# A change to a kernel

A Trainium2 kernel in raw Bass. Each change is traced through the code before it is run; then its result is given, and at the end why.

## The inputs

From the reference program:

~~~python
kernel_name = 'mk_gps_d1_gnn_r8_c3a2b9'
~~~

The reference program's inputs, by name, type and shape:

~~~text
x: float32 [384, 1024]
src: int32 [6144]
dst: int32 [6144]
edge_type_5: int32 [6144]
L0_gnn_edge_type_weights: float32 [4]
L0_gnn_wq: float32 [1024, 1024]
L0_gnn_bq: float32 [1024]
L0_gnn_wk: float32 [1024, 1024]
L0_gnn_bk: float32 [1024]
L0_gnn_wv: float32 [1024, 1024]
L0_gnn_bv: float32 [1024]
L0_gnn_wiq: float32 [1024, 1024]
L0_gnn_biq: float32 [1024]
L0_gnn_wik: float32 [1024, 1024]
L0_gnn_bik: float32 [1024]
L0_gnn_wiv: float32 [1024, 1024]
L0_gnn_biv: float32 [1024]
L0_gnn_wo: float32 [1024, 1024]
L0_gnn_bo: float32 [1024]
L0_mix_Wq: float32 [1024, 1024]
L0_mix_Wk: float32 [1024, 1024]
L0_mix_Wv: float32 [1024, 1024]
L0_mix_Wo: float32 [1024, 1024]
L0_mix_Wf: float32 [256, 64]
L0_ffn_Wr: float32 [1024, 8]
L0_ffn_br: float32 [8]
L0_ffn_W1: float32 [8, 1024, 2048]
L0_ffn_b1: float32 [8, 2048]
L0_ffn_W2: float32 [8, 2048, 1024]
L0_ffn_b2: float32 [8, 1024]
~~~

## The kernel

This version passes the check below. Parts that the changes do not touch are left out, as marked.

~~~python
from contextlib import ExitStack
import concourse.bass as bass
from concourse import mybir
F32 = mybir.dt.float32
F32R = mybir.dt.float32r
BF16 = mybir.dt.bfloat16
I32 = mybir.dt.int32
U32 = mybir.dt.uint32
ALU = mybir.AluOpType
ACT = mybir.ActivationFunctionType
AX = mybir.AxisListType
P = 128
N = 384
NT = N // P
DM = 1024
KT = DM // P
H = 16
HD = DM // H
FD = 256
E = 6144
EB = 3
ET = E // P // EB
NE = 8
DF = 2048
FT = DF // P
SLOTS = P
ROUNDS = -(-N // SLOTS)
MORE = 1 + (ROUNDS - 1) * NE
EPS = 1e-5
NEG = -1e30
SCALE = HD ** -0.5
PIECE = KT * P
UNIT = 2 * PIECE
RAW = 4
TURN = 2 * RAW
SPLIT = 4
AHEAD = 3
BANKS = 4
TURNS = 11
C = N
LAYER_PIECES = TURNS * TURN
PAIRS = TURN
T_V, V2, T_Q, Q2, T_K, K2, OUT = (PAIRS + 2 * TURN + i * TURN for i in range(7))
WIDE = {k for first, count in ((0, 4), (V2, 4), (OUT, 8)) for k in range(first, first + 2 * count, 2)}
EDGE_AT = [T_V + 6, T_V + 7, *range(V2, T_Q, 2), *range(T_Q, T_K + 2)]
EDGE_SLOT = {k: s for s, k in enumerate(EDGE_AT)}
UNITS = 16
F_TURNS = UNITS // RAW
F_PIECES = 2 * UNITS
FIRST2 = 4
MIX_AT = FIRST2 + 1
WO = OUT + TURN
UP = 3
EDGE_STEPS = 26
MASK_STEPS = 14
PRE = 4
def build(nc, x, edges, etw, bias, wall, wf, wr, br, wffn, bffn, yrows, out):
    rows = yrows
    y_dram = nc.dram_tensor("y_rows", (NE * C, DM), F32, kind="Internal").ap()
    b_dram = nc.dram_tensor("b_dram", (3, NE * 3 * KT, P), BF16, kind="Internal").ap()
    with ExitStack() as ctx:
        def sb(name, shape, dt=F32):
            return ctx.enter_context(nc.sbuf_tensor(name, shape, dt))
        def sem(name):
            return ctx.enter_context(nc.semaphore(name))
        bank = [ctx.enter_context(nc.psum_tensor(f"bank{i}", [P, 512], F32)) for i in range(2 * BANKS)]
        raw = sb("raw", [P, RAW, UNIT])
# ... lines 68 to 110 left out
        hi_ring = [whi[:, i:i + 2, :].rearrange("p a n -> p (a n)") for i in (0, 2)] + [a_all[:, i * UNIT:(i + 1) * UNIT] for i in (0, 1)]
        lo_ring = [wlo[:, i:i + 2, :].rearrange("p a n -> p (a n)") for i in (0, 2)] + [m[:, 2 * UNIT:3 * UNIT] for m in (a_all, t_all)]
# ... lines 113 to 163 left out
        raw_in = [sem(f"raw_in{i}") for i in range(RAW)]
        consts = sem("consts")
        hi_done = sem("hi_done")
        lo_done = sem("lo_done")
# ... lines 168 to 284 left out
        def gp_bank(name, i):
            return bank[BANKS + gp[name, i] % BANKS]
        def gp_take(eng, name, i):
            n = gp[name, i] - BANKS
            if n >= 0:
                eng.wait_ge(gp_act if gp_by[n] == "act" else gp_dve, gp_by[:n + 1].count(gp_by[n]))
        def gp_wait(eng, name, i):
            eng.wait_ge(gp_full, gp[name, i] + 1)
# ... lines 293 to 295 left out
        proj_bank = [bank[3], bank[7]]
        starts = [k for k in range(LAYER_PIECES) if k - 1 not in WIDE]
        fill_start = {h: K2 + FIRST2 + h for h in range(KT - FIRST2)}
        fill_start.update({MIX_AT + 3 * j: OUT + 2 * j for j in range(4)})
        fill_start[H + 1] = WO
        def width(k):
            return 2 if k in WIDE else 1
        def ahead(k):
            before = starts[starts.index(k) - 1] if k else 0
            return [n for n in starts if before < n + width(n) - SPLIT <= k]
        def part(k):
            return raw[:, (k // 2) % RAW, (k % 2) * PIECE:(k % 2 + width(k)) * PIECE]
        def ring(m, k):
            return m[:, k % SPLIT:k % SPLIT + width(k), :].rearrange("p a n -> p (a n)")
        def take(eng, n):
            j = n - (K2 - V2 + 2 * NT)
            if j >= 0:
                if j >= 2:
                    eng.wait_ge(evicted, 4 * KT + j - 1)
            elif n in (0, 1):
                eng.wait_ge(qk_lo, 2 * KT - 1 + n)
            elif n in (2, 3):
                eng.wait_ge(gp_dve, gp_by[:gp["feat", 4 * H - 6 + n] + 1].count("dve"))
            elif n == 6:
                eng.wait_ge(mix_done, H)
            elif n == 7:
                eng.wait_ge(mix_done, H)
            elif n - 4 < KT:
                eng.wait_ge(evicted, n - 4 + 1)
            elif n - 4 < KT + 2 * NT:
                eng.wait_ge(v2_done, n - 4 - KT + 1)
            else:
                eng.wait_ge(evicted, n - 4 - 2 * NT + 1)
        def ring_bank(n):
            j = n - (K2 - V2 + 2 * NT)
            if j >= 0:
                return proj_bank[j % 2]
            return bank[2 + n] if n < 4 else bank[(2 + n) % 4]
        def feature(h, i):
            g, part_ = i % 2, i // 2
            b = gp_bank("feat", 4 * h + i)
            if h % 2:
                return qf[g][:, part_, :], b[:, 0:N]
            if part_ == 0:
                return kf[g][:, 0:2, :], b[:, :].rearrange("p (t f) -> p t f", t=2)
            return kf[g][:, 2, :], b[:, 0:FD]
        def kv_bank(g):
            return bank[0][:, 2 * P * (g % 2):2 * P * (g % 2) + 2 * (HD + 1)]
        block = ctx.enter_context(nc.Block())
        @block.sync
        def _(sp):
            for t in range(NT):
                sp.dma_start(x_tok[:, t, :], x[t]).then_inc(in_x[t], 16)
            def fetch(n):
                sp.wait_ge(lo_done, 2 * n + 2)
                dst = raw[:, n % RAW, :]
                quarter = dst.rearrange("p (j n) -> p j n", j=4)
                k = 2 * n
                if k < PAIRS or V2 <= k < T_Q:
                    first, m = (8, n) if k < PAIRS else (32, n - V2 // 2)
                    for i in range(2):
                        src = wall[first + m // 2 * 2 + i].rearrange("p (f h n) -> p f h n", f=2, h=2)
                        sp.dma_start(quarter[:, 2 * i:2 * i + 2, :], src[:, :, m % 2, :]).then_inc(raw_in[n % RAW], 16)
                elif k < T_V:
                    c = n - PAIRS // 2
                    for i in range(2):
                        sp.dma_start(dst[:, i * PIECE:(i + 1) * PIECE],
                                     wall[4 * i + c // 2][:, c % 2 * PIECE:(c % 2 + 1) * PIECE]).then_inc(raw_in[n % RAW], 16)
                elif k < OUT:
                    first = 28 if k < V2 else 12 + (k - T_Q) // TURN * 4
                    sp.dma_start(dst, wall[first + n % 4]).then_inc(raw_in[n % RAW], 32)
                else:
                    m = n - OUT // 2
                    o = m % 2
                    src = wall[36 + o * 4:40 + o * 4].rearrange("j p (w h n) -> p j w h n", w=2, h=2)
                    sp.dma_start(quarter, src[:, :, 1 - m // 4, m // 2 % 2, :]).then_inc(raw_in[n % RAW], 32)
            fetch(0)
            for dst, src in ((biases[:, :], bias), (wr_sb[:, :, :], wr), (br_sb[:, :], br), (etw_sb[:, :], etw),
                             (wf_sb[0:HD, :], wf), (wf_sb[HD:P, :], wf), (bffn_sb[:, :], bffn.rearrange("p e g -> p (e g)"))):
                sp.dma_start(dst, src).then_inc(in_small, 16)
            sp.wait_ge(consts, 1)
            for n in range(LAYER_PIECES // 2):
                if n:
                    fetch(n)
                z = n - RAW
                if 0 <= z < NE * C // P:
                    sp.dma_start(rows[z * P:(z + 1) * P, :].rearrange("p (a n) -> p a n", a=8),
                                 zero[:, :].rearrange("p (a n) -> p a n", a=1).to_broadcast([P, 8, 128])).then_inc(zeroed, 16)
                elif NE * C // P <= z < NE * C // P + NE:
                    e = z - NE * C // P
                    sp.dma_start(y_dram[e * C + SLOTS:(e + 1) * C, :].rearrange("(p r) (a n) -> p (r a) n", p=P, a=8),
                                 zero[:, :].rearrange("p (a n) -> p a n", a=1).to_broadcast([P, (ROUNDS - 1) * 8, 128])).then_inc(zeroed, 16)
            def unit(g, u, e):
                sp.wait_ge(lo_done, g * F_PIECES + LAYER_PIECES + 2 * u + 2)
                dst = raw[:, u % RAW, :].rearrange("p (j n) -> p j n", j=4)
                if u < 8:
                    for i in range(2):
                        src = wffn[bass.ds(e * UNITS + u // 2 * 2 + i, 1)].rearrange("a p (f h n) -> (a p) f h n", f=2, h=2)
                        sp.dma_start(dst[:, 2 * i:2 * i + 2, :], src[:, :, u % 2, :]).then_inc(raw_in[u % RAW], 16)
                else:
                    src = wffn[bass.ds(e * UNITS + u // 4 * 4, 4)].rearrange("j p (q n) -> p j q n", q=4)
                    sp.dma_start(dst, src[:, :, u % 4, :]).then_inc(raw_in[u % RAW], 32)
            def expert(g, e, e_next, row):
                for u in range(PRE, UNITS):
                    unit(g, u, e)
                    if u == UNITS // 2 and row is not None:
                        sp.wait_ge(x_turned, 2 * g + 2)
                        sp.wait_ge(scattered, 16 * 2 * NT)
                        sp.dma_start(x_slot, rows[bass.ds(row, SLOTS), :]).then_inc(x_in, 16)
                if e_next is not None:
                    for u in range(PRE):
                        unit(g + 1, u, e_next)
            sp.wait_ge(b_out, 32)
            sp.wait_ge(b_zero, 1)
            sp.dma_start(b16[0:3 * NE, :], b_dram.rearrange("n (e g) p -> (n e) (g p)", e=NE)).then_inc(b_in, 16)
            for u in range(PRE):
                unit(0, u, 0)
            with sp.Fori(0, NE - 1) as g:
                expert(g, g, g + 1, (g + 1) * C)
            sp.wait_ge(busy_ready, 4)
            busiest = sp.value_load(extra[0:1, 0:1], min_val=0, max_val=NE - 1)
            more = sp.value_load(over[0:1, 0:1], min_val=0, max_val=1)
            expert(NE - 1, NE - 1, busiest, busiest * C + SLOTS)
            with sp.If(more > 0):
                expert(NE, busiest, 0, SLOTS)
                for r in range(1, ROUNDS):
                    with sp.Fori(0, NE - 1) as e:
                        expert(r * NE + e + 1, e, e + 1, (e + 1) * C + r * SLOTS)
                    if r + 1 < ROUNDS:
                        expert(r * NE + NE, NE - 1, 0, (r + 1) * SLOTS)
                    else:
                        expert(r * NE + NE, NE - 1, busiest, busiest * C + SLOTS)
            expert(more * MORE + NE, busiest, None, None)
            for o in range(2):
                for t in range(NT):
                    sp.wait_ge(fin, NT * o + t + 1)
                    sp.dma_start(out[t][:, o * 512:(o + 1) * 512], x_tok[:, t, o * 512:(o + 1) * 512]).then_inc(stored, 16)
            sp.wait_ge(stored, 16 * 2 * NT)
        @block.gpsimd
        def _(pool):
            pool.memset(zero[:, :], 0.0).then_inc(consts, 1)
            pool.memset(ident[:, :], 0.0).then_inc(consts, 1)
# ... lines 438 to 462 left out
            for n in range(3):
# ... lines 464 to 466 left out
                if n < 2:
                    pool.wait_ge(b_parts, 3 * n + 2)
                    pool.tensor_tensor(b_left, b_left if n else bffn_sb[:, :], b_part[n], ALU.subtract).then_inc(b_parts, 1)
                    pool.wait_ge(b_parts, 3 * n + 3)
            def expert(g, e):
                pool.wait_ge(biased, g + 1)
                pool.tensor_copy(pick[:, :], picks[:, bass.ds(e, 1)].to_broadcast([P, P])).then_inc(pick_ready, 1)
            for h in range(H + 4):
                if h < H:
                    pool.wait_ge(qf_hi, h + 1)
                    pool.tensor_tensor(qf_s[h % 2][:, 1, :, :], qf[h % 2], qf_s[h % 2][:, 0, :, :].bitcast(F32), ALU.subtract).then_inc(qf_lo, 1)
                if h % 2 == 1 and h >= 5:
                    c = (h - 5) // 2
# ... lines 480 to 501 left out
            def split2_lo(c):
                for m in range(2):
                    pool.wait_ge(qk_hi, 2 * KT + 2 * c + m + 1)
                    pool.tensor_tensor(qk2[:, m, 1, :], dense[:, m * KT + c, :], qk2[:, m, 0, :].bitcast(F32), ALU.subtract)\
                        .then_inc(qk_lo, 1)
            def mo_low(kh, n):
                pool.wait_ge(mo_hi, n)
                hi_, lo_ = mo_s[kh]
                pool.tensor_tensor(lo_, moT[:, 4 * kh:4 * kh + 4, :], hi_.bitcast(F32), ALU.subtract).then_inc(mo_lo, 1)
            mo_low(1, 1)
            split2_lo(0)
            for h in range(H + 3):
                if h % 2 == 1 and (h + 1) // 2 < KT:
                    split2_lo((h + 1) // 2)
                if h % 2 == 0 and h >= 4:
                    c = (h - 4) // 2
                    pool.wait_ge(av_hi, c + 1)
                    pool.tensor_tensor(T_lo[:, c, :], norm[:, 1, :], T_hi[:, c, :].bitcast(F32), ALU.subtract).then_inc(av_done, 1)
                if 1 <= h <= H:
                    g = h - 1
                    pool.wait_ge(v_hi, g + 1)
                    pool.tensor_tensor(v_s[:, :, 1, :], v_tok[:, :, g, 0:HD], v_s[:, :, 0, :].bitcast(F32), ALU.subtract).then_inc(v_lo, 1)
                if h == FIRST2:
                    mo_low(0, 2)
# ... lines 526 to 531 left out
            for c in range(2):
                for t in range(NT):
                    pool.indirect_dma_start(out=rows, out_offset=bass.IndirectOffsetOnAxis(ap=posi[:, c, t:t + 1].bitcast(U32), axis=0),
                                            in_=mo_t[:, t, :], in_offset=None).then_inc(scattered, 16)
            pool.wait_ge(busy_ready, 4)
# ... lines 537 to 546 left out
            for t in range(NT):
                for c in range(2):
                    pool.indirect_dma_start(out=yg[2 * t + c], out_offset=None, in_=y_dram,
                                            in_offset=bass.IndirectOffsetOnAxis(ap=posg[:, c, t:t + 1].bitcast(U32), axis=0)).then_inc(got[2 * t + c], 16)
        @block.scalar
        def _(act):
            seq = [0]
            def link(ins):
                seq[0] += 1
                ins.then_inc(act_seq, 1)
                act.wait_ge(act_seq, seq[0])
            def hi(k):
                if k % 2 == 0:
                    act.wait_ge(raw_in[(k // 2) % RAW], (k // TURN + 1) * 32)
                act.wait_ge(used, k + width(k))
                act.activation(ring(whi, k), part(k), ACT.Copy).then_inc(hi_done, width(k))
            def v_out(o):
                for t in range(NT):
                    if t < NT - 1:
                        act.wait_ge(v_full, (NT - 1) * o + t + 1)
                    else:
                        act.wait_ge(used, 4 * o + 4 + SPLIT)
                    act.activation(v_tok[:, t, H // 2 * o:H // 2 * (o + 1), 0:HD],
                                   bank[NT * o + t][:, :].rearrange("p (h d) -> p h d", d=HD), ACT.Copy).then_inc(v_done, 1)
            def qk_high(c, m):
                if c >= 2:
                    act.wait_ge(gp_full, gp["feat", 8 * (c - 2) + 7] + 1)
                act.wait_ge(used, PAIRS + 2 * c + m + 1 + SPLIT)
                act.activation(qk[c % 2][:, m, 0, :], bank[2 + m][:, 0:N], ACT.Copy).then_inc(qk_hi, 1)
            def t_high(first, n, j, b):
                act.wait_ge(used, first + j + 1 + SPLIT)
                act.activation(T_hi[:, j, :], ring_bank(n)[:, 0:N], ACT.Identity,
                               bias=biases[:, b * KT + j:b * KT + j + 1]).then_inc(t_hi_done, 1)
# ... lines 580 to 582 left out
            for i in range(KT):
                gp_wait(act, "xnT", i)
                act.activation(A_hi[:, i, :], gp_bank("xnT", i)[:, 0:N], ACT.Copy).then_inc(hi_copy, 1)
            hi(2)
            act.wait_ge(in_small, 16 * 7)
            act.activation(wf_s[:, 0, :], wf_sb[:, :], ACT.Copy).then_inc(wf_split, 1)
            act.wait_ge(sp_abs, 1)
            link(act.activation(small[:, 40:44], small[:, 36:40], ACT.Exp, scale=-1.0))
# ... lines 591 to 594 left out
            for n in range(3):
                for i in range(2):
                    w = min(P, NE * 3 * KT - i * P)
                    r = 2 * n + i
                    act.activation(b_turn[0:w, n, i, :], bank[3 + r // 4][0:w, r % 4 * P:(r % 4 + 1) * P], ACT.Copy).then_inc(b_copied, 1)
            act.wait_ge(b_copied, 6)
            for i in range(2):
# ... lines 602 to 613 left out
            def kv_high(g):
                own, other = (slice(HD * (p % 2), HD * (p % 2) + HD) for p in (g, g + 1))
                b = kv_bank(g).rearrange("p (f d) -> p f d", f=2)
                act.wait_ge(kv_full, g // 2 * 2 + 2)
                if g >= 2:
                    act.wait_ge(mix_full, g - 1)
                act.activation(kv[g % 2][:, 0, :, own], b[:, :, 0:HD], ACT.Copy)
                act.activation(kv[g % 2][:, 0, :, other], b[:, :, HD:HD + 1].to_broadcast([P, 2, HD]), ACT.Copy).then_inc(kv_hi, 1)
            def features(h):
                if h >= 2 and h % 2 == 0:
                    act.wait_ge(kv_full, h)
                elif h >= 3:
                    act.wait_ge(qf_lo, h - 1)
                for i in range(4):
                    dst, src = feature(h, i)
                    gp_wait(act, "feat", 4 * h + i)
                    act.activation(dst, src, ACT.Relu, scale=-1.0).then_inc(feat_relu, 1)
                    act.wait_ge(feat_relu, 4 * h + i + 1)
                    act.activation(dst, dst, ACT.Exp, scale=-1.0).then_inc(feat_exp, 1)
                if h % 2:
                    act.wait_ge(feat_done, h + 1)
                    if h >= 3:
                        act.wait_ge(mix_full, h - 1)
                    for g in range(2):
                        act.activation(qf_s[g][:, 0, :, :], qf[g], ACT.Copy).then_inc(qf_hi, 1)
            for h in range(H + 2):
                k = PAIRS + 2 + h
# ... lines 641 to 653 left out
            def mo_high(kh):
                act.activation(mo_s[kh][0], moT[:, 4 * kh:4 * kh + 4, :], ACT.Copy).then_inc(mo_hi, 1)
            def split2_hi(c):
                if c >= 1:
                    act.wait_ge(sc_full, NT * 2 * c)
                act.wait_ge(evicted, 4 * KT + c + 1)
                for m in range(2):
                    act.activation(qk2[:, m, 0, :], dense[:, m * KT + c, :], ACT.Copy).then_inc(qk_hi, 1)
            for k in starts:
                if k < PAIRS + 2 + H + 2 or k >= K2 + FIRST2:
                    continue
                for n in ahead(k):
# ... lines 666 to 673 left out
                if k < V2:
                    if k == T_V + 4:
                        act.wait_ge(gp_full, gp["feat", 4 * H - 1] + 1)
                    t_high(T_V, k - T_V, k - T_V, 4)
                elif k < T_Q:
                    o = (k - V2) // 4
                    if (k - V2) % 4 == 2:
                        for t in range(NT):
# ... lines 682 to 687 left out
                            act.activation(v_tok[:, t, H // 2 * o:H // 2 * (o + 1), 0:HD],
                                           ring_bank(KT + NT * o + t)[:, :].rearrange("p (h d) -> p h d", d=HD), ACT.Copy).then_inc(v2_done, 1)
                elif k < Q2:
                    t_high(T_Q, k - V2 + 2 * NT, k - T_Q, 0)
                elif T_K <= k < K2:
                    t_high(T_K, k - V2 + 2 * NT, k - T_K, 2)
            act.wait_ge(biv_ready, 4)
            for h in range(H + 3):
                if 2 <= h < H + 2:
                    g = h - 2
                    act.wait_ge(pt_full, NT * g + NT)
                    act.activation(probT[:, 0, NT - 1, :], pt_bank[NT - 1][:, 0:N], ACT.Copy).then_inc(pt_hi, 1)
                if h % 2 == 1 and (h + 1) // 2 < KT:
                    split2_hi((h + 1) // 2)
                if h == FIRST2:
                    act.wait_ge(used, OUT + SPLIT)
                    mo_high(0)
                for n in ahead(fill_start[h]) if h in fill_start else ():
                    hi(n)
                if h % 2 == 0 and h >= 4:
                    c = (h - 4) // 2
                    act.wait_ge(used, (OUT if c < KT // 2 else OUT + 4) + SPLIT)
                    act.wait_ge(av_sum, 2 * c + 2)
                    act.activation(T_hi[:, c, :], norm[:, 1, :], ACT.Copy).then_inc(av_hi, 1)
                if h < H:
                    for t in range(NT):
                        act.wait_ge(sc_done, NT * h + t + 1)
                        act.activation(prob[h % 2][:, t, :], prob[h % 2][:, t, :], ACT.Exp, scale=-1.0,
                                       bias=small[:, 64 + 16 * (h % 2) + t:65 + 16 * (h % 2) + t],
                                       accum_out=small[:, 68 + 16 * (h % 2) + t:69 + 16 * (h % 2) + t]).then_inc(exp_done, 1)
                if 1 <= h <= H:
                    g = h - 1
                    for t in range(NT - 1):
                        act.wait_ge(pt_full, NT * g + t + 1)
                        act.activation(probT[:, 0, t, :], pt_bank[t][:, 0:N], ACT.Copy).then_inc(pt_hi, 1)
                if 2 <= h < H + 2:
                    g = h - 2
                    act.wait_ge(av_full, g + 1)
                    if g >= 1:
                        act.wait_ge(av_sum, g)
                    act.activation(norm[0:HD, 0, :], av_bank[HD:P, 0:N], ACT.Identity,
                                   bias=biv2[HD:P, g // 2, g % 2:g % 2 + 1]).then_inc(av_left, 1)
                if 1 <= h <= H:
                    act.activation(v_s[:, :, 0, :], v_tok[:, :, h - 1, 0:HD], ACT.Copy).then_inc(v_hi, 1)
                if h < H:
                    act.wait_ge(inv_ready, h + 1)
                    for t in range(1, NT):
                        i = 76 + 16 * (h % 2) + t
                        last = act.activation(prob[h % 2][:, t, :], prob[h % 2][:, t, :], ACT.Copy, scale=small[:, i:i + 1])
                    last.then_inc(prob_act, 1)
            def x2_copy(c):
                act.wait_ge(x2_turned, c + 1)
                act.activation(dense[:, c, :], bank[(0, 1, 3, 7)[c % 4]][:, 0:N], ACT.Copy).then_inc(x2_out, 1)
            def hi_f(g, u):
                act.wait_ge(raw_in[u % RAW], g * F_TURNS * 32 + (TURNS * 32 + (u // RAW + 1) * 32))
                act.wait_ge(used, g * F_PIECES + LAYER_PIECES + SPLIT + 2 * (u - UP))
                act.activation(hi_ring[u % RAW], raw[:, u % RAW, :], ACT.Copy).then_inc(hi_done, 2)
            for k in starts[starts.index(WO) + 1:]:
                for n in ahead(k):
                    hi(n)
            act.wait_ge(used, LAYER_PIECES - 2 + SPLIT)
            hi_f(0, 0)
            for c in range(KT // 2):
                x2_copy(c)
            act.activation(small[:, 156:157], ident[:, 0:1], ACT.Sqrt)
            for c in range(KT // 2, KT):
                x2_copy(c)
            act.wait_ge(var_ready, 2)
            act.activation(small[:, 8:8 + NT], small[:, 4:4 + NT], ACT.Sqrt).then_inc(std_ready, 1)
            act.wait_ge(used, LAYER_PIECES + SPLIT)
            hi_f(0, 1)
            act.wait_ge(nm_ready, 1)
            for t in range(NT):
                act.activation(mo_t[:, t, :], x_tok[:, t, :], ACT.Identity, bias=small[:, 148 + t:149 + t], scale=small[:, t:t + 1]).then_inc(xl_ready, 1)
            hi_f(0, 2)
            def x_high(p):
                for j in range(2):
                    act.wait_ge(x_turned, 2 * p + j + 1)
                    act.activation(xt[:, 4 * j:4 * j + 4, 0, :], bank[6 + j][:, :].rearrange("p (k c) -> p k c", k=4), ACT.Copy).then_inc(x_hi, 1)
            def h_copy(g, b):
                act.wait_ge(used, g * F_PIECES + LAYER_PIECES + SPLIT + 4 * b + 4)
                act.activation(h_row[:, b % 2, :], bank[b % 2][:, :], ACT.Copy).then_inc(h_copied, 1)
            def h_high(g, b):
                act.wait_ge(h_turned, 4 * g + b + 1)
                act.activation(hid[:, 4 * b:4 * b + 4, 0, :], bank[4 + b % 2][:, :].rearrange("p (k c) -> p k c", k=4), ACT.Relu).then_inc(h_hi, 1)
            def y_copy(g, i):
                act.wait_ge(used, g * F_PIECES + LAYER_PIECES + SPLIT + 24 + 8 * i)
                if i == 0:
                    act.wait_ge(y_in, g * 32 + 32)
                act.activation(y_row[:, i * 512:(i + 1) * 512], bank[2 + i][:, :], ACT.Copy).then_inc(y_copied, 1)
            def y_store(g, i, row):
                y_copy(g, i)
                act.wait_ge(y_copied, 2 * g + i + 3)
                act.dma_start(y_dram[bass.ds(row, SLOTS), i * 512:(i + 1) * 512], y_row[:, i * 512:(i + 1) * 512]).then_inc(y_in, 16)
            def expert(g, row):
                for u in range(UNITS):
                    if u in (2, 4, 6, 8):
                        h_copy(g, u // 2 - 1)
                    if u in (3, 5, 7, 9):
                        h_high(g, u // 2 - 1)
                    if row is None and u == 8:
                        act.wait_ge(y_in, g * 32 + 32)
                        act.wait_ge(g_turned, 1)
                        act.activation(backT, bank[6][:, 0:N].rearrange("p (t n) -> p t n", t=NT), ACT.Copy).then_inc(g_out, 1)
                    if u == 12:
                        if row is None:
                            y_copy(g, 0)
                        else:
                            y_store(g, 0, row)
                    if u == 14 and row is not None:
                        x_high(g + 1)
                    if row is not None or u + UP < UNITS:
                        hi_f(g, u + UP)
                if row is None:
                    y_copy(g, 1)
                else:
                    y_store(g, 1, row)
            act.sem_inc(y_copied, 2)
            act.sem_inc(y_in, 32)
            act.wait_ge(zeroed, 16 * (NE * C // P + NE))
            x_high(0)
# ... lines 809 to 822 left out
        def _(pe):
            def piece(k, dst, rhs_hi, rhs_lo, half=None):
                if half != 1:
                    pe.wait_ge(lo_done, k + 1 + TURN)
                w_hi = ring(whi, k).rearrange("p (c o) -> p c o", c=KT)
                w_lo = ring(wlo, k).rearrange("p (c o) -> p c o", c=KT)
                for c in range(KT) if half is None else range(4 * half, 4 * half + 4):
                    pe.matmul(dst, w_hi[:, c, :], rhs_hi[:, c, :], start=(c == 0), stop=False)
                    pe.matmul(dst, w_hi[:, c, :], rhs_lo[:, c, :], start=False, stop=False)
                    last = pe.matmul(dst, w_lo[:, c, :], rhs_hi[:, c, :], start=False, stop=(c == KT - 1))
                if half != 0:
                    last.then_inc(used, 1)
            def wide(k, t, dst, x_hi, x_lo, first, last, chunks=range(4)):
                pe.wait_ge(lo_done, k + 2 + TURN)
                w_hi = ring(whi, k).rearrange("p (j c n) -> p c j n", j=4, c=4)
                w_lo = ring(wlo, k).rearrange("p (j c n) -> p c j n", j=4, c=4)
                out4 = dst[:, :].rearrange("p (j n) -> p j n", j=4)
                tok = slice(t * P, (t + 1) * P)
                for c in chunks:
                    pe.matmul(out4, x_hi[:, c, tok], w_hi[:, c, :, :], start=(first and c == 0), stop=False)
                    pe.matmul(out4, x_hi[:, c, tok], w_lo[:, c, :, :], start=False, stop=False)
                    ins = pe.matmul(out4, x_lo[:, c, tok], w_hi[:, c, :, :], start=False, stop=(last and c == 3))
                return ins
            pe.sem_inc(used, SPLIT)
            pe.sem_inc(biased, 1)
            pe.wait_ge(consts, 6)
            pe.wait_ge(xn_ready, NT)
# ... lines 850 to 889 left out
            def mix(g):
                pe.wait_ge(kv_ready, g + 1)
                if g >= 2:
                    pe.wait_ge(mix_done, g - 1)
                pe.wait_ge(qf_lo, g + 1)
                for n, (kv_part, q_part) in enumerate(((0, 0), (0, 1), (1, 0))):
                    for f in range(2):
                        last = pe.matmul(bank[1 - g % 2][:, 0:N], kv[g % 2][:, kv_part, f, :], qf_s[g % 2][:, q_part, f, :],
                                         start=(n == 0 and f == 0), stop=(n == 2 and f == 1))
                last.then_inc(mix_full, 1)
# ... lines 900 to 1007 left out
            def wo_tile(m, t):
                o, kh = m % 2, m // 2
                ins = wide(WO + 2 * m, t, bank[BANKS * o + t], T_hi[:, 4 * kh:4 * kh + 4], T_lo[:, 4 * kh:4 * kh + 4], kh == 0, kh == 1)
                if t == NT - 1:
                    ins.then_inc(used, 2)
                elif kh == 1:
                    ins.then_inc(x2_full, 1)
# ... lines 1015 to 1066 left out
            def turn_x2(chunks, tiles):
                for c in chunks:
                    b = bank[(0, 1, 3, 7)[c % 4]]
                    if c >= KT // 2 and 0 in tiles:
                        pe.wait_ge(x2_out, c - KT // 2 + 1)
                    for t in tiles:
                        ins = pe.transpose(b[:, t * P:(t + 1) * P], x_tok[:, t, c * P:(c + 1) * P], ident[:, :])
                    if NT - 1 in tiles:
                        ins.then_inc(x2_turned, 1)
            def score(chunks):
                for c in chunks:
                    pe.wait_ge(x2_out, c + 1)
                    for t in range(NT):
                        ins = pe.matmul(bank[2][:, t * NE:(t + 1) * NE], dense[:, c, t * P:(t + 1) * P], wr_sb[:, c, :],
                                        start=False, stop=True, skip_group_check=True)
                return ins
# ... lines 1083 to 1117 left out
            def turn_x(p):
                pe.wait_ge(x_in, 16 * p)
                for j in range(2):
                    for k in range(4):
                        last = pe.transpose(bank[6 + j][:, k * P:(k + 1) * P], x_slot[:, (4 * j + k) * P:(4 * j + k + 1) * P], ident[:, :])
                    last.then_inc(x_turned, 1)
            def turn_h(g, b):
                pe.wait_ge(h_copied, 4 * g + b + 1)
                if b >= 2:
                    pe.wait_ge(h_lo, 4 * g + b - 1)
                for k in range(4):
                    last = pe.transpose(bank[4 + b % 2][:, k * P:(k + 1) * P], h_row[:, b % 2, k * P:(k + 1) * P], ident[:, :])
                last.then_inc(h_turned, 1)
            def bias_row(b, col, final):
                return pe.matmul(bank[b][:, :], pick2 if final else pick[:, :], b16[:, col:col + 512], start=True, stop=False)
            def unit(g, u, b, lhs, final):
                pe.wait_ge(lo_done, g * F_PIECES + LAYER_PIECES + TURN + 2 * u + 2)
                w_hi, w_lo = (m[u % RAW].rearrange("p (j c n) -> p c j n", j=4, c=4) for m in (hi_ring, lo_ring))
                for c in range(4):
                    for n, (x_part, w) in enumerate(((0, w_hi), (0, w_lo), (1, w_hi))):
                        last = pe.matmul(bank[b][:, :].rearrange("p (j n) -> p j n", j=4), lhs[:, c, x_part, :], w[:, c, :, :],
                                         start=False, stop=(final and c == 3 and n == 2))
                last.then_inc(used, 2)
            def combine(g, i):
                pe.wait_ge(y_copied, 2 * g + i + 3)
                for t in range(NT):
                    pe.matmul(bank[(0, 1, 4, 5, 6, 7)[NT * i + t]][:, :], backT[:, t, :], y_row[:, i * 512:(i + 1) * 512],
                              start=True, stop=True).then_inc(comb_full, 1)
            def expert(g, final):
                pe.wait_ge(x_lo, 2 * g + 1)
                if final:
                    pe.wait_ge(pick2_ready, 1)
                else:
                    pe.wait_ge(pick_ready, g + 1)
                if final:
                    pe.wait_ge(g_ready, 1)
                    for t in range(NT):
                        last = pe.transpose(bank[6][:, t * P:(t + 1) * P], back[:, t, :], ident[:, :])
                    last.then_inc(g_turned, 1)
                for b in range(4):
                    bias_row(b % 2, 512 * b, final)
                    unit(g, 2 * b, b % 2, xt[:, 0:4], False)
                    if b == 0:
                        pe.wait_ge(x_lo, 2 * g + 2)
                    if b >= 1:
                        turn_h(g, b - 1)
                    unit(g, 2 * b + 1, b % 2, xt[:, 4:8], True)
                for i in range(2):
                    pe.wait_ge(y_copied, 2 * g + i + 1)
                    ins = bias_row(2 + i, DF + 512 * i, final)
                    if i == 1:
                        ins.then_inc(biased, 1)
                    for q in range(4):
                        if i == 0:
                            pe.wait_ge(h_lo, 4 * g + q + 1)
                        unit(g, 8 + 4 * i + q, 2 + i, hid[:, 4 * q:4 * q + 4], q == 3)
                        if i == 0 and q == 0:
                            turn_h(g, 3)
                        if i == 1 and q == 0 and not final:
                            turn_x(g + 1)
                        if i == 1 and q == 1 and final:
                            pe.wait_ge(g_out, 1)
                            combine(g, 0)
                if final:
                    combine(g, 1)
# ... lines 1183 to 1192 left out
        def _(dve):
            seq = [0]
            def link(ins):
                seq[0] += 1
                ins.then_inc(dve_seq, 1)
                dve.wait_ge(dve_seq, seq[0])
            dve.sem_inc(lo_done, TURN)
            def lo(k):
                dve.wait_ge(hi_done, k + width(k))
                dve.tensor_tensor(ring(wlo, k), part(k), ring(whi, k).bitcast(F32), ALU.subtract).then_inc(lo_done, width(k))
            mv = small[:, 12:12 + 2 * NT].rearrange("p (t a) -> p t a", a=2)
            st = small[:, 96:96 + 12 * NT].rearrange("p (t a b) -> p t a b", a=2, b=6)
# ... lines 1205 to 1224 left out
            for t in range(NT):
                dve.tensor_scalar(mo_t[:, t, :], x_tok[:, t, :], mv[:, t, 0:1], small[:, t:t + 1], ALU.subtract, ALU.mult).then_inc(xn_ready, 1)
            lo(0)
            for i in range(KT):
# ... lines 1229 to 1239 left out
            dve.wait_ge(wf_split, 1)
            dve.tensor_tensor(wf_s[:, 1, :], wf_sb[:, :], wf_s[:, 0, :].bitcast(F32), ALU.subtract).then_inc(wf_split, 1)
            neg, ab, ln = small[:, 32:36], small[:, 36:40], small[:, 44:48]
            link(dve.tensor_scalar(neg, etw_sb[:, :], -1.0, None, ALU.mult))
# ... lines 1244 to 1263 left out
            def qk_low(c, m):
                dve.wait_ge(qk_hi, 2 * c + m + 1)
                dve.tensor_tensor(qk[c % 2][:, m, 1, :], bank[2 + m][:, 0:N], qk[c % 2][:, m, 0, :].bitcast(F32), ALU.subtract).then_inc(qk_lo, 1)
            def t_low(n, j, b):
                dve.wait_ge(t_hi_done, j + 1 + (0 if n < KT else KT if n < Q2 - V2 + 2 * NT else 2 * KT))
                dve.scalar_tensor_tensor(out=T_lo[:, j, :], in0=ring_bank(n)[:, 0:N], scalar=biases[:, b * KT + j:b * KT + j + 1],
                                         in1=T_hi[:, j, :].bitcast(F32), op0=ALU.add, op1=ALU.subtract).then_inc(evicted, 1)
            qk_low(0, 0)
            lo(12)
            qk_low(0, 1)
            def mix_out(g):
                own, other = (slice(HD * (p % 2), HD * (p % 2) + HD) for p in (g, g + 1))
                o = bank[1 - g % 2]
                dve.wait_ge(mix_full, g + 1)
                if g >= 4:
                    dve.wait_ge(mix_norm, (g - 4) // 2 + 1)
                dve.tensor_scalar(norm[own, g // 2 % 2, :], o[other, 0:N], 1e-6, None, ALU.add).then_inc(norm_ready, 1)
                dve.tensor_copy(moT[own, g // 2, :], o[own, 0:N]).then_inc(mix_done, 1)
            def invert(c, half):
                dve.wait_ge(norm_ready, 2 * c + 2)
                n = norm[:, c % 2, half * N // 2:(half + 1) * N // 2]
                dve.reciprocal(n, n).then_inc(norm_inv, 1)
            for h in range(H + 2):
# ... lines 1287 to 1292 left out
                for g in (h - 2, h - 1) if h >= 2 and h % 2 == 0 else ():
# ... lines 1294 to 1297 left out
                    dve.tensor_tensor(kv[g % 2][:, 1, :, other], b[:, :, HD:HD + 1].to_broadcast([P, 2, HD]),
                                      kv[g % 2][:, 0, :, other].bitcast(F32), ALU.subtract).then_inc(kv_ready, 1)
                if k < T_V:
                    qk_low(h // 2 + 1, h % 2)
# ... lines 1302 to 1304 left out
                if h < H:
                    for i in range(4):
                        dst, src = feature(h, i)
                        dve.wait_ge(feat_exp, 4 * h + i + 1)
                        dve.scalar_tensor_tensor(out=dst, in0=src, scalar=0.0, in1=dst, op0=ALU.max, op1=ALU.add).then_inc(gp_dve, 1)
                        if i == 3:
                            dve.wait_ge(gp_dve, gp_by[:gp["feat", 4 * h + i] + 1].count("dve"))
                            dve.sem_inc(feat_done, 1)
                if h >= 3:
                    invert((h - 3) // 2, (h - 3) % 2)
# ... lines 1315 to 1322 left out
            def edge_step(ins):
                steps[0] += 1
                ins.then_inc(edup_done, 1)
                dve.wait_ge(edup_done, steps[0])
            def edge_keys(m):
# ... lines 1328 to 1335 left out
                edge_step(dve.tensor_tensor(ekey, ekey, ed, ALU.add))
                dve.sem_inc(ekey_ready, 1)
                edge_step(dve.tensor_scalar(eval_, ety, 0.0, 4.0, ALU.is_equal, ALU.mult))
                edge_step(dve.tensor_tensor(eval_, eval_, ety, ALU.add))
# ... lines 1340 to 1342 left out
            def evict2(k):
                first, b = (Q2, 1) if k < T_K else (K2, 3)
                dve.wait_ge(used, k + 1 + SPLIT)
                dve.tensor_scalar(dense[:, b // 2 * KT + k - first, :], ring_bank(k - V2 + 2 * NT)[:, 0:N],
                                  biases[:, b * KT + k - first:b * KT + k - first + 1], None, ALU.add).then_inc(evicted, 1)
            def edge_hots(m, q):
                if 4 * m + q >= 2:
                    dve.wait_ge(hots_used, 4 * m + q - 1)
                for i in range(4):
                    c = 4 * q + i
                    dve.tensor_scalar(hot_s[q % 2][:, i, :], node_iota, es[:, c:c + 1], None, ALU.is_equal)
                    last = dve.tensor_scalar(hot_d[q % 2][:, i, :], node_iota, ed[:, c:c + 1], eval_[:, c:c + 1], ALU.is_equal, ALU.mult)
                last.then_inc(hots_ready, 1)
# ... lines 1356 to 1371 left out
                def step(ins):
                    steps[0] += 1
                    ins.then_inc(mask_steps, 1)
                    dve.wait_ge(mask_steps, m * MASK_STEPS + steps[0])
# ... lines 1376 to 1388 left out
            for k in starts:
                if k < PAIRS + 2 + H + 2 or k >= K2 + FIRST2:
                    continue
                for i in ahead(k):
# ... lines 1393 to 1399 left out
                if k < V2:
                    if k == T_V + 4:
                        dve.wait_ge(mix_full, H)
                    t_low(n, k - T_V, 4)
                elif T_Q <= k < Q2:
                    t_low(n, k - T_Q, 0)
                elif T_K <= k < K2:
                    t_low(n, k - T_K, 2)
                elif k >= T_Q:
                    evict2(k)
                if m >= 0:
# ... lines 1411 to 1418 left out
            def low_p(g, t):
                dve.wait_ge(pt_hi, NT * g + t + 1)
                dve.tensor_tensor(probT[:, 1, t, :], pt_bank[t][:, 0:N], probT[:, 0, t, :].bitcast(F32), ALU.subtract).then_inc(pt_lo, 1)
            for h in range(H + 2):
                s = 64 + 16 * (h % 2)
                for t in range(NT):
                    if t == NT - 1 and h >= 2:
                        low_p(h - 2, NT - 1)
                    if h < H:
                        dve.wait_ge(sc_full, NT * h + t + 1)
                        dve.tensor_tensor_reduce(out=prob[h % 2][:, t, :], in0=sc_bank[t][:, 0:N], in1=mask8[:, t, :],
                                                 scale=-SCALE, scalar=3e38, op0=ALU.add, op1=ALU.min,
                                                 accum_out=small[:, s + t:s + t + 1]).then_inc(sc_done, 1)
                if 1 <= h <= KT - FIRST2:
                    evict2(K2 + FIRST2 + h - 1)
                i = h - 1 - MIX_AT
                if 0 <= i < 4 * NT:
                    j, t = divmod(i, NT)
                    if t < NT - 1:
                        dve.wait_ge(mixo_full, (NT - 1) * j + t + 1)
                    else:
                        dve.wait_ge(used, OUT + 2 * j + 2 + SPLIT)
                    r = x_tok[:, t, j % 2 * 512:(j % 2 + 1) * 512]
                    dve.tensor_tensor(r, proj_bank[i % 2][:, :], r, ALU.add).then_inc(mixo_added, 1)
                for n in ahead(fill_start[h]) if h in fill_start else ():
                    lo(n)
                if 1 <= h <= H:
                    for t in range(NT - 1):
                        low_p(h - 1, t)
                if h < H:
                    dve.wait_ge(exp_done, NT * h + NT)
                    dve.reciprocal(small[:, s + 12:s + 12 + NT], small[:, s + 4:s + 4 + NT]).then_inc(inv_ready, 1)
                    dve.wait_ge(inv_ready, h + 1)
                    dve.tensor_scalar(prob[h % 2][:, 0, :], prob[h % 2][:, 0, :], small[:, s + 12:s + 13], None, ALU.mult).then_inc(prob_ready, 1)
                if h >= 2:
                    g = h - 2
                    if g % 2 == 0 and g >= 2:
                        dve.wait_ge(av_done, g // 2)
                    dve.wait_ge(av_left, g + 1)
                    dve.tensor_tensor(norm[HD * (g % 2):HD * (g % 2) + HD, 1, :], av_bank[0:HD, 0:N], norm[0:HD, 0, :], ALU.add)\
                       .then_inc(av_sum, 1)
            def lo_f(g, u):
                dve.wait_ge(hi_done, g * F_PIECES + LAYER_PIECES + 2 * u + 2)
                dve.tensor_tensor(lo_ring[u % RAW], raw[:, u % RAW, :], hi_ring[u % RAW].bitcast(F32), ALU.subtract)\
                   .then_inc(lo_done, 2)
            for k in range(WO + 2, LAYER_PIECES, 2):
                for n in ahead(k):
                    lo(n)
            for o in range(2):
                for t in range(NT):
                    if t < NT - 1:
                        dve.wait_ge(x2_full, (NT - 1) * o + t + 1)
                    else:
                        dve.wait_ge(used, LAYER_PIECES - 2 + 2 * o + SPLIT)
                    r = x_tok[:, t, o * 512:(o + 1) * 512]
                    dve.tensor_tensor(r, bank[BANKS * o + t][:, :], r, ALU.add).then_inc(x2_added, 1)
                dve.wait_ge(x2_added, NT * o + NT)
                for t in range(NT):
                    last = dve.bn_stats(st[:, t, o, :], x_tok[:, t, o * 512:(o + 1) * 512])
                if o == 0:
                    lo_f(0, 0)
            link(last)
            inverse_std(1)
            negr, nmr = small[:, 144:144 + NT], small[:, 148:148 + NT]
            link(dve.tensor_scalar(negr, small[:, 0:NT], -1.0, None, ALU.mult))
            dve.tensor_tensor(nmr, mv[:, :, 0], negr, ALU.mult).then_inc(nm_ready, 1)
            cen, ex, wsm, srt = (rt[:, i] for i in range(4))
            sel = rt[:, 4:6]
            tm = rt[:, 6:8]
            ti = rt[:, 8]
            csum = small[:, 136:144]
            dve.wait_ge(logits, 1)
            for t in range(NT):
                last = dve.scalar_tensor_tensor(out=ex[:, t, :], in0=csum, scalar=mv[:, t, 0:1], in1=bank[2][:, t * NE:(t + 1) * NE],
                                                op0=ALU.mult, op1=ALU.subtract)
            link(last)
            for t in range(NT):
                last = dve.scalar_tensor_tensor(out=cen[:, t, :], in0=ex[:, t, :], scalar=negr[:, t:t + 1], in1=br_sb[:, :],
                                                op0=ALU.mult, op1=ALU.add)
            link(last)
            for t in range(NT):
                last = dve.max(srt[:, t, :], cen[:, t, :])
            link(last)
            for t in range(NT):
                last = dve.max_index(top_i[:, t, :], srt[:, t, :], cen[:, t, :])
            link(last)
# ... lines 1505 to 1521 left out
            def x_low(p):
                for j in range(2):
                    dve.wait_ge(x_hi, 2 * p + j + 1)
                    dve.tensor_tensor(xt[:, 4 * j:4 * j + 4, 1, :], bank[6 + j][:, :].rearrange("p (k c) -> p k c", k=4),
                                      xt[:, 4 * j:4 * j + 4, 0, :].bitcast(F32), ALU.subtract).then_inc(x_lo, 1)
            def h_low(g, b):
                dve.wait_ge(h_hi, 4 * g + b + 1)
                dve.scalar_tensor_tensor(out=hid[:, 4 * b:4 * b + 4, 1, :], in0=bank[4 + b % 2][:, :].rearrange("p (k c) -> p k c", k=4), scalar=0.0,
                                         in1=hid[:, 4 * b:4 * b + 4, 0, :].bitcast(F32), op0=ALU.max, op1=ALU.subtract).then_inc(h_lo, 1)
            def add_row(t, c):
                dve.wait_ge(got[2 * t + c], 16)
                link(dve.scalar_tensor_tensor(out=x_tok[:, t, :], in0=yg[2 * t + c], scalar=wgt[:, c, t:t + 1],
                                              in1=x_tok[:, t, :], op0=ALU.mult, op1=ALU.add))
            def expert(g, final):
                for u in range(UNITS):
                    if u in (3, 5, 7, 9):
                        h_low(g, u // 2 - 1)
                    if u == 14 and not final:
                        x_low(g + 1)
                    if final and u + UP == UNITS - 1:
                        for i in range(NT):
                            add_row(i // 2, i % 2)
                    if not final or u + UP < UNITS:
                        lo_f(g, u + UP)
            x_low(0)
            dve.tensor_tensor(cen, srt, srt[:, :, 0:1].to_broadcast([P, NT, NE]), ALU.subtract).then_inc(cent, 1)
            cnt_s, top, owner = (busy[:, i, :] for i in range(3))
            link(dve.tensor_copy(cnt_s, cnt))
# ... lines 1550 to 1577 left out
            link(dve.tensor_tensor(w8, wgt, is8, ALU.mult))
            link(dve.tensor_tensor(wgt, wgt, w8, ALU.subtract))
            link(dve.tensor_tensor(w8[:, 0, :], w8[:, 0, :], w8[:, 1, :], ALU.add))
            link(dve.tensor_tensor(val[:, 0, :], val[:, 0, :], val[:, 1, :], ALU.add))
# ... lines 1582 to 1598 left out
def kernel(**inputs):
# ... lines 1600 to 1603 left out
    def pieces(w):
        return w.reshape(KT, P, KT, P).transpose(0, 3, 2, 1).reshape(KT, P, PIECE)
    def units(p):
        return p.reshape(-1, 2, P, PIECE).transpose(0, 2, 1, 3).reshape(-1, P, UNIT)
    def columns(v):
        return v.reshape(-1, P).T
    g = {k[7:]: v for k, v in a.items() if k.startswith("L0_gnn_")}
    first = [a["L0_mix_Wq"], a["L0_mix_Wk"], a["L0_mix_Wv"], g["wq"], g["wiq"], g["wk"], g["wik"], g["wv"], g["wiv"]]
# ... lines 1612 to 1614 left out
    w2 = a["L0_ffn_W2"].reshape(NE, 2, KT, P, KT, P).transpose(0, 4, 1, 3, 2, 5).reshape(NE, 2 * KT, P, PIECE)
    wffn = units(np.concatenate([w1, w2], axis=1).reshape(-1, P, PIECE))
    edges = np.stack([v.reshape(EB, ET, P) for v in (a["src"], a["dst"], a["edge_type_5"])], axis=1)
    arrays = {
# ... lines 1619 to 1631 left out
    aps = {k[3:]: nc.dram_tensor(k, v.shape, mybir.dt.from_np(v.dtype), kind="ExternalInput").ap() for k, v in arrays.items()}
    yrows = nc.dram_tensor("yrows", (NE * C, DM), F32, kind="Internal").ap()
    out = nc.dram_tensor("out", (NT, P, DM), F32, kind="ExternalOutput").ap()
# ... lines 1635 to 1638 left out
~~~

## The check

Each version is built for the chip and then run in the instruction-level simulator with its race detector on. The run must end, and the outputs must be finite and agree with the reference within bounds. A version can fail by a data race, a semaphore race, a deadlock, NaN or inf, wrong values, a read of memory that it has not written, or a refusal by the build. The simulator fills memory that was never written with NaN and refuses most reads of bytes that still belong to an earlier tile. The race detector takes semaphore waits and drains, with what follows from them, as order. Queue order serves between TensorE's matmuls and transposes, except in the row-tile case below; on another engine it does not order a compute instruction's write after an earlier compute instruction's read, whatever the distance. It also counts as data races, when nothing orders them, two engines on one PSUM bank and 32-partition quadrant, reads included; two matmuls from different row tiles of one tiling mode into one bank and quadrant; and two Pool instructions in which different Q7 cores both read or both write the same 16 partitions, the cores being counted from each operand's start partition. A wait on an engine's compute instruction covers its earlier compute instructions. Most reads of SBUF or PSUM bytes last written under another tensor's name are refused, padding included.

## Change 1, to the kernel above

~~~diff
--- before.py
+++ after.py
@@ -341,6 +341,14 @@
             return kf[g][:, 2, :], b[:, 0:FD]
         def kv_bank(g):
             return bank[0][:, 2 * P * (g % 2):2 * P * (g % 2) + 2 * (HD + 1)]
+        def ring_f(m, u):
+            return m[u % RAW].rearrange("p (j n) -> p j n", j=4)
+        def raw_f(u):
+            w = u % UNITS
+            if w >= 8:
+                return raw[:, u % RAW, :].rearrange("p (j n) -> p j n", j=4)
+            pair = raw[:, u % RAW - w % 2:u % RAW - w % 2 + 2, :].rearrange("p i (f h n) -> p h (i f) n", f=2, h=2)
+            return pair[:, w % 2]
         block = ctx.enter_context(nc.Block())
         @block.sync
         def _(sp):
@@ -386,13 +394,15 @@
                     sp.dma_start(y_dram[e * C + SLOTS:(e + 1) * C, :].rearrange("(p r) (a n) -> p (r a) n", p=P, a=8),
                                  zero[:, :].rearrange("p (a n) -> p a n", a=1).to_broadcast([P, (ROUNDS - 1) * 8, 128])).then_inc(zeroed, 16)
             def unit(g, u, e):
-                sp.wait_ge(lo_done, g * F_PIECES + LAYER_PIECES + 2 * u + 2)
                 dst = raw[:, u % RAW, :].rearrange("p (j n) -> p j n", j=4)
-                if u < 8:
+                if u < 8 and u % 2 == 0:
+                    sp.wait_ge(lo_done, g * F_PIECES + LAYER_PIECES + 2 * u + 4)
                     for i in range(2):
-                        src = wffn[bass.ds(e * UNITS + u // 2 * 2 + i, 1)].rearrange("a p (f h n) -> (a p) f h n", f=2, h=2)
-                        sp.dma_start(dst[:, 2 * i:2 * i + 2, :], src[:, :, u % 2, :]).then_inc(raw_in[u % RAW], 16)
-                else:
+                        src = wffn[bass.ds(e * UNITS + u + i, 1)].rearrange("a p n -> (a p) n")
+                        sp.dma_start(raw[:, u % RAW + i, :], src).then_inc(raw_in[u % RAW], 16)
+                    sp.sem_inc(raw_in[u % RAW + 1], 32)
+                elif u >= 8:
+                    sp.wait_ge(lo_done, g * F_PIECES + LAYER_PIECES + 2 * u + (4 if u in (8, 10) else 2))
                     src = wffn[bass.ds(e * UNITS + u // 4 * 4, 4)].rearrange("j p (q n) -> p j q n", q=4)
                     sp.dma_start(dst, src[:, :, u % 4, :]).then_inc(raw_in[u % RAW], 32)
             def expert(g, e, e_next, row):
@@ -739,9 +749,11 @@
                 act.wait_ge(x2_turned, c + 1)
                 act.activation(dense[:, c, :], bank[(0, 1, 3, 7)[c % 4]][:, 0:N], ACT.Copy).then_inc(x2_out, 1)
             def hi_f(g, u):
-                act.wait_ge(raw_in[u % RAW], g * F_TURNS * 32 + (TURNS * 32 + (u // RAW + 1) * 32))
+                w = u % UNITS
+                if w >= 8 or w % 2 == 0:
+                    act.wait_ge(raw_in[u % RAW], g * F_TURNS * 32 + (TURNS * 32 + (u // RAW + 1) * 32))
                 act.wait_ge(used, g * F_PIECES + LAYER_PIECES + SPLIT + 2 * (u - UP))
-                act.activation(hi_ring[u % RAW], raw[:, u % RAW, :], ACT.Copy).then_inc(hi_done, 2)
+                act.activation(ring_f(hi_ring, u), raw_f(u), ACT.Copy).then_inc(hi_done, 2)
             for k in starts[starts.index(WO) + 1:]:
                 for n in ahead(k):
                     hi(n)
@@ -1459,7 +1471,7 @@
                        .then_inc(av_sum, 1)
             def lo_f(g, u):
                 dve.wait_ge(hi_done, g * F_PIECES + LAYER_PIECES + 2 * u + 2)
-                dve.tensor_tensor(lo_ring[u % RAW], raw[:, u % RAW, :], hi_ring[u % RAW].bitcast(F32), ALU.subtract)\
+                dve.tensor_tensor(ring_f(lo_ring, u), raw_f(u), ring_f(hi_ring, u).bitcast(F32), ALU.subtract)\
                    .then_inc(lo_done, 2)
             for k in range(WO + 2, LAYER_PIECES, 2):
                 for n in ahead(k):
~~~

### Trace

1. The diff, hunk by hunk.
 - Helpers: `ring_f` splits a ring slot into four 512-column parts. `raw_f` gives a strided view over a pair of `raw` slots for w < 8, and the plain slot for w >= 8.
 - SP `unit`: even u < 8 loads two whole rows of `wffn` into slots u%4 and u%4+1. Both DMAs signal `raw_in[u%4]`, and a `sem_inc` of 32 goes to `raw_in[u%4+1]`. Odd u < 8 issues nothing. Units 8 and 10 wait for 2 more on `lo_done`.
 - ACT `hi_f`: odd w < 8 drops its `raw_in` wait; both operands become `[P, 4, 512]`.
 - DVE `lo_f`: the same views.

2. Is the data the same? The old form put source row i, part f, half u%2 into quarter 2i+f.
 - The new DMA copies `wffn[e*16+u+i]` whole, 2048 columns, into slot s+i. For even u, `u // 2 * 2 + i` equals u+i, so the rows agree.
 - `raw_f` has column strides i 2048, f 1024, h 512, n 1. `(i f)` merges to count 4, stride 1024, since 2048 = 2*1024. Taking h = w%2 gives part 2i+f = row i, part f, half w%2.
 - For u=5, w=5, the slots are 0:2 and h=1, which is right. For u=17, w=1, `u % RAW - w % 2` = 0. For u=18, w=2, the slots are 2:4, and u=3 of the next expert uses 2:4 with h=1. The values are identical.

3. Shapes and legality. Each `hi_ring` and `lo_ring` entry is `[P, 2048]`, which splits as 4 by 512. PE already reads these slots as `(j c n)` with j=4, the same column order. The new operands have one partition dim and two free dims, starting at partition 0, in SBUF. The bitcast keeps the element size. The DMA source `"a p n -> (a p) n"` has a of size 1, giving `[128, 2048]` against `raw[:, slot, :]`, also `[128, 2048]`. Each row is one contiguous 8 KiB run. No shape mismatch appears.

4. When may the slots be overwritten? DVE starts `lo_done` at 8, so after layer piece k it is k+9, and after the layer it is 96. After unit v of g=0 it is 96+2v+2. A wait of 88+2u+4 therefore means unit u-3 is finished; +2 means u-4.
 - u=0: 92, layer units 40 and 41 finished, the last users of slots 0 and 1.
 - u=2: 96, layer units 42 and 43 finished.
 - u=4: unit 1 finished. Units 0 and 1 both read slots 0 and 1, and both are covered.
 - u=6: unit 3 finished, covering the readers of slots 2 and 3.
 - u=8 writes slot 0. Unit 5 still reads slot 0, and +4 gives unit 5. u=9 writes slot 1, and +2 gives unit 5.
 - u=10 writes slot 2, with +4 giving unit 7; u=11 with +2 gives unit 7. u=12 to 15 are plain slots and wait for units 8 to 11.
 - Next expert: u=0 waits for unit 13, u=2 for unit 15. With `F_PIECES` = 32 per g the arithmetic repeats.
 ACT's reads are included, since `lo_f` first waits on `hi_done` of the same unit.

5. Does odd `hi_f` read landed data? `hi_f(g,4)` waits for 352+64 on `raw_in[0]`. The u=4 pair supplies 16+16, so only both full completions reach it. The Trainium skill's DMA page says only the full increment shows that the data landed; the count requires the full 32. `hi_f(g,5)` follows on the same queue behind that wait, and no write to slots 0 or 1 is issued before unit 5 is subtracted. For g's unit 3, the wait was in `hi_f(g-1,18)`, or in `hi_f(0,2)` for the first expert. `row` is non-None in every expert preceding another, so units 16 to 18 always run. DVE is behind `hi_done`.

6. Do the odd semaphores still count right? `raw_in[1]` has 352 after 11 layer turns. It gets +32 by SP at u=0, +32 at u=4, and DMAs of 32 at u=9 and u=13. `hi_f(0,9)` waits for 352+96 = 448, which is 352+32+32+32. `hi_f(0,13)` waits for 480. `raw_in[3]` repeats this with u=2, 6, 11, 15.
 - Could an early `sem_inc` satisfy another's wait? At u=0 SP has passed `lo_done` 92, which follows the last ACT wait on layer unit 41. At u=2 it has passed 96, covering unit 43. For the next expert, u=0 follows `lo_f` of unit 13, whose ACT wait had passed.
 - Unit 9's DMA is issued after both `sem_inc`s by the same engine, so 448 needs its whole 32. Unit 13's DMA waits for unit 9 to be subtracted. No wait has alternative increments.
 - `sem_inc` of 32 on a DMA-driven semaphore also stands at `act.sem_inc(y_in, 32)`, and 32 is a multiple of 16.

7. Can the later waits close a cycle?
 - u=2 before the loop needs 96. All layer `hi` calls precede `hi_f(0,0)` on ACT, and the layer `lo` calls precede `lo_f(0,0)` on DVE. Neither needs FFN data.
 - Unit 4 needs unit 1 subtracted. Units 0 and 1 land together, and before `hi_f(0,1)` ACT waits for `used` >= 88+4, which the layer's own pieces reach. The calls `lo_f(0,1)` and `lo_f(0,2)` lie in left-out lines, but their old waits were no weaker.
 - Unit 8 needs unit 5. `hi_f(g,5)` comes at ACT's u=2, long before unit 8 at u=5. The x load following it now waits for unit 5 instead of 4; its consumer is `turn_x(g+1)`, at PE unit 12. DVE's `x_low(g+1)` stands at u=14, after `lo_f(g,5)` at u=2.
 - Unit 10 needs unit 7, at ACT's u=4. `hi_f(g,10)` comes at u=7.
 - `hi_f(g,18)` at ACT's u=15 needs next unit 2, waiting for unit 15. `lo_f(g,15)` stands at DVE's u=12 and `hi_f(g,15)` at ACT's u=12. `hi_f(g,16)` at u=13 needs next unit 0, waiting for unit 13 subtracted at u=10.
 - In the last expert nothing beyond u=15 is consumed or loaded. Every wait points backwards.

8. Branches. `busiest` and `e + 1` enter the changed DMAs only as the DRAM index `e * UNITS + u + i`, with the maximum at e=7: 112+6+1 = 119, inside 128 rows. Each expert still adds 128 per raw semaphore, so `more * MORE + NE` keeps matching the counts.

9. Weighing. The riskiest access is the read of slot 0 by odd unit 5 while unit 8 is about to be loaded there. The `(4 if u in (8, 10) else 2)` wait closes it. The unguarded odd reads are closed by the even unit's full 32 on `raw_in`. The remaining doubt is how the builder handles the merged `(i f)` view, whose strides do merge. The forecast is that the version passes.

Verdict before the run: it passes the check (chance of passing: 92 in 100).

### Result

The version passed the check. It also gave the right result on a Trainium2 chip.

## Why change 1 passed

A near version failed with a data race:

~~~text
RaceCondition: Single-core race (core 0)
WRITE(raw) without proper synchronization with prior op READ(raw) which is DVE instruction #824, but this WRITE is only synchronized with DVE instructions through #823. The current op is SDMA packets on HWDGE queue of SP (qSPDynamicHW) engines 0,1,2,3,4,5,6,7,8,9,10,11,12,13,14,15 (#111 on engine 0).
Prior Instruction I-9426 : DVE TensorTensor out=[dt.float32r@wlo_set+2048:[[4096, 128], [1, 2048]]] in=[dt.float32@raw_set+512:[[8192, 128], [1024, 4], [1, 512]], dt.float32@whi_set+2048:[[4096, 128], [1, 2048]]] op=AluOpType.subtract  update:S[lo_done]+=2
[cut]
~~~

From that version to this one:

~~~diff
--- before.py
+++ after.py
@@ -403,5 +403,5 @@
                     sp.sem_inc(raw_in[u % RAW + 1], 32)
                 elif u >= 8:
-                    sp.wait_ge(lo_done, g * F_PIECES + LAYER_PIECES + 2 * u + 2)
+                    sp.wait_ge(lo_done, g * F_PIECES + LAYER_PIECES + 2 * u + (4 if u in (8, 10) else 2))
                     src = wffn[bass.ds(e * UNITS + u // 4 * 4, 4)].rearrange("j p (q n) -> p j q n", q=4)
                     sp.dma_start(dst, src[:, :, u % 4, :]).then_inc(raw_in[u % RAW], 32)
~~~

From w < 8, `raw_f` makes each unit read both slots of its pair. Unit 5 (u%4 = 1, h = 1) reads slots 0 and 1, yet unit 8 reloads slot 0. By the code, after unit v of g = 0 `lo_done` is 98+2v. Unit 8's old wait of 88+16+2 = 106 shows only unit 4 subtracted. The passing line `(4 if u in (8, 10) else 2)` makes it 108, which is unit 5. For unit 10 it makes 112, unit 7, the last reader of slot 2. Units 9 and 11 reach 108 and 112 with +2.

The message fits this. The prior DVE read starts at `raw_set+512` with step 1024, count 4, so it spans slots 0 and 1 at h = 1, and its `wlo_set+2048` output is ring slot 1. The write was synchronized only through DVE #823, with the read at #824. The message does not name the write's unit; likely it is unit 8's `dma_start` against unit 5's `lo_f`. Unit 10 against unit 7 has the same shape; no message shows it.

The deciding rule, that the SP write must wait for every reader of the slot, comes from the code's counts and from the message.

The trace in hindsight. The forecast was right. Step 4 decided it: "Unit 5 still reads slot 0, and +4 gives unit 5", recounted as 88+16+4 = 108 = 98+2*5. Step 5's 352+64, step 6's 448 and 480, and step 8's row 119 recount correctly. Step 7 rested on left-out lines for `lo_f(0,1)` and `lo_f(0,2)`; the pass shows that this run did not hang there. The pass also settles step 9's doubt about the merged `(i f)` view: it built, and the values agreed, on the chip too.

To carry over. When a change lets a later consumer read a buffer slot that used to belong to its neighbour, recompute for every write into that slot, including the first ones after the layout changes back, which reader is last and whether the semaphore count waited for covers it.
